# A change to a kernel

A Trainium2 kernel in raw Bass. Each change is traced through the code before it is run; then its result is given, and at the end why.

## The inputs

The reference program's inputs, by name, type and shape:

~~~text
x: float32 [2, 2048, 512]
ctx_768: float32 [2, 128, 384]
g_xattn: float32 [2]
g_ffn: float32 [2]
L0_xattn_Wq: float32 [512, 512]
L0_xattn_bq: float32 [512]
L0_xattn_Wkv: float32 [1024, 384]
L0_xattn_bkv: float32 [1024]
L0_xattn_Wo: float32 [512, 512]
L0_xattn_bo: float32 [512]
L0_ffn_w_router: float32 [512]
L0_ffn_W_qkv: float32 [1536, 512]
L0_ffn_W_out: float32 [512, 512]
L0_ffn_g1: float32 [512]
L0_ffn_g2: float32 [512]
L0_ffn_W1: float32 [1365, 512]
L0_ffn_W2: float32 [1365, 512]
L0_ffn_W3: float32 [512, 1365]
L1_xattn_Wq: float32 [512, 1024]
L1_xattn_Wk: float32 [384, 1024]
L1_xattn_Wv: float32 [384, 1024]
L1_xattn_Wo: float32 [1024, 512]
L1_xattn_bo: float32 [512]
L1_ffn_w1: float32 [2048, 512]
L1_ffn_conv_w: float32 [2048, 1, 3]
L1_ffn_conv_b: float32 [2048]
L1_ffn_w2: float32 [512, 2048]
~~~

## The kernel

This version passes the check below. Parts that the changes do not touch are left out, as marked.

~~~python
from contextlib import ExitStack, contextmanager
import numpy as np
import concourse.bass as bass
from concourse import mybir
ALU = mybir.AluOpType
ACT = mybir.ActivationFunctionType
AX = mybir.AxisListType
F32 = mybir.dt.float32
F32R = mybir.dt.float32r
BF16 = mybir.dt.bfloat16
I8 = mybir.dt.int8
I32 = mybir.dt.int32
P = 128
NB = 2
S = 2048
D = 512
KD = D // P
# ... lines 18 to 21 left out
TILE = 512
SUB = TILE // P
LAPS = S // TILE
STEPS = NB * LAPS
# ... lines 26 to 33 left out
MC = DH2 // P
BN = 6
LN_EPS = 1e-5
# ... lines 37 to 40 left out
def stage_semaphores(nc, prefix):
    handles = []
    def sem(name):
        handles.append(nc.alloc_semaphore(name=prefix + name))
        return handles[-1]
    yield sem
    nc.clear_and_free_semaphores(handles)
    nc.all_engine_barrier()
def need(eng, sem, value):
    if not (isinstance(value, int) and value <= 0):
        eng.wait_ge(sem, value)
# ... lines 52 to 54 left out
def run_steps(eng, step, ahead, front=1):
# ... lines 56 to 69 left out
def tile_view(x):
    return x.rearrange("(b n c p) d -> b n p c d", b=NB, c=SUB, p=P)
def constants(nc, ctx, io):
    c = {}
    def sb(name, shape, dt):
        c[name] = ctx.enter_context(nc.sbuf_tensor(name, shape, dt))
        return c[name]
    ident, identb = sb("ident", [P, P], F32), sb("identb", [P, P], BF16)
    ones = sb("ones", [P, P], F32)
    pick = sb("pick", [P, HG, P], BF16)
    half = sb("minus_half", [P, SUB], F32)
    graw, gates = sb("gates_raw", [P, 4], F32), sb("gates", [P, 4], F32)
    made, loaded = ctx.enter_context(nc.semaphore("const_made")), ctx.enter_context(nc.semaphore("gates_loaded"))
# ... lines 83 to 110 left out
def context_tensors(nc, ctx, L):
    sb = lambda n, s, d: ctx.enter_context(nc.sbuf_tensor(L["name"] + n, s, d))
    kh, kl = (sb(n, [P, L["inner"] // P, NB, CTX], F32R) for n in ("k_high", "k_low"))
    return kh, kl, sb("V", [P, NB, L["inner"]], F32)
class ContextStage:
    def __init__(self, nc, ctx, sem, io, L, kept_tensors, banks, side=None):
        sb = lambda n, s: ctx.enter_context(nc.sbuf_tensor(L["name"] + n, s, F32, side=side))
        inner, MT = L["inner"], L["inner"] // P
        self.io, self.L, self.banks = io, L, banks
        self.kh, self.kl, self.V = kept_tensors
        self.cT, self.wk, self.wv = sb("ctxT", [P, KC, NB * CTX]), sb("wk", [P, KC, inner]), sb("wv", [P, KC, inner])
        self.kT = sb("kT", [P, MT, NB, CTX])
        if L["bias"]:
            self.bk, self.bv = sb("bk", [P, MT]), sb("bv", [P, inner])
        self.loaded, self.made, self.kept_k, self.kept_v, self.high, self.low = (
            sem("kv_" + n) for n in ("loaded", "made", "kept_k", "kept_v", "high", "low"))
        self.MT, self.NV = MT, NB * (inner // TILE)
        self.n_loads = 5 if L["bias"] else 3
    def load(self, sp):
        rows = lambda x: x.rearrange("(k p) n -> p k n", p=P)
        io, L = self.io, self.L
# ... lines 132 to 173 left out
    def keep_v(self, act, parts=None):
# ... lines 175 to 185 left out
    sb = lambda n, s, d=F32: ctx.enter_context(nc.sbuf_tensor("S_" + n, s, d, side="right"))
# ... lines 187 to 193 left out
def narrow_attention(nc, io, cst, L, chosen):
    dh, inner = L["dh"], L["inner"]
    QT = inner // P
    name = L["name"]
    scale = float(dh) ** -0.5
    tg = cst["gates"][:, L["gate"]:L["gate"] + 1]
    tgf = cst["gates"][:, 2:3]
    CHUNKS = NB * NC
    SLOTS = GROUPS * STEPS
    with stage_semaphores(nc, name) as sem, ExitStack() as ctx, ExitStack() as main:
        sb = lambda n, s, d=F32: main.enter_context(nc.sbuf_tensor(name + n, s, d))
        keep = lambda n, s, d=F32: ctx.enter_context(nc.sbuf_tensor(name + n, s, d, side="right"))
        wo, wr = keep("wo", [P, QT, D]), keep("w_router", [P, D])
        R, N2 = ([keep(f"{n}{i}", [P, SUB, D]) for i in range(2)] for n in ("res", "xn2_"))
        oT_last = keep("oT1", [P, QT, TILE])
        junk = keep("junk", [P, D])
# ... lines 210 to 219 left out
        kh, kl, V = context_tensors(nc, main, L)
        wqh, wql = sb("wq_high", [P, KD, inner], F32R), sb("wq_low", [P, KD, inner], F32R)
        bq, bo = sb("bq", [P, QT]), sb("bo", [P, D])
        X = sb("x", [P, SUB, D])
# ... lines 224 to 226 left out
        oT = [sb("oT0", [P, QT, TILE]), oT_last]
        wq = oT_last[:, :, :].rearrange("p q n -> p (q n)").rearrange("p (k n) -> p k n", k=KD)
        pr = sb("probs", [P, HG, TILE])
        rz = sb("rz", [P, TILE])
        stats, mv = sb("stats", [P, SUB, BN]), sb("mv", [P, SUB, 2])
        var, rstd = sb("var", [P, SUB]), sb("rstd", [P, SUB])
# ... lines 233 to 236 left out
        SC = ctx.enter_context(nc.psum_tensor(name + "SC", [P, HG, TILE], F32))
        with ExitStack() as early:
            stage = ContextStage(nc, early, sem, io, L, (kh, kl, V), [SC[:, i, :] for i in range(HG)], side="right")
# ... lines 240 to 242 left out
        PJ = ctx.enter_context(nc.psum_tensor(name + "PJ", [P, TILE], F32))
        TX = ctx.enter_context(nc.psum_tensor(name + "TX", [P, KD, P], F32))
        OB = ctx.enter_context(nc.psum_tensor(name + "OB", [P, TILE], F32))
        ZB = ctx.enter_context(nc.psum_tensor(name + "ZB", [P, TILE], F32))
# ... lines 247 to 255 left out
        stored = [sem(f"stored{i}") for i in range(2)]
# ... lines 257 to 265 left out
        w_mm, fin, biased = sem("out_made"), sem("x_added"), sem("res_biased")
# ... lines 267 to 272 left out
        part, ranked, hots, found, id_kept, id_ok = (sem(n) for n in (
            "rank_parts", "ranked", "hot_ready", "tokens_found", "tokens_kept", "idx_ready"))
# ... lines 275 to 294 left out
        def store(sp, n):
            par = n % 2
            sp.wait_ge(p_xn, SUB * (n + 1))
            sp.dma_start(xn_dr[n // LAPS, n % LAPS], N2[par][:, :, :]).then_inc(stored[par], 16)
            sp.wait_ge(p_done, SUB * (n + 1))
            sp.dma_start(out_dr[n // LAPS, n % LAPS], R[par][:, :, :]).then_inc(stored[par], 16)
# ... lines 301 to 305 left out
            pool.tensor_tensor(rstd2[:, one_col], var2[:, one_col], cst["minus_half"][:, 0:1], ALU.pow).then_inc(p_rs, 1)
# ... lines 307 to 370 left out
        def project_out(pe, n, c, part, parts):
            if part == 0:
                pe.wait_ge(o_ok, QT * (n + 1))
            for k in range(part * QT // parts, (part + 1) * QT // parts):
                mm = pe.matmul(out_bank(n, c), oT[n % 2][:, k, c * P:(c + 1) * P], wo[:, k, :],
                               start=k == 0, stop=k == QT - 1)
            if part == parts - 1:
                mm.then_inc(w_mm, 1)
# ... lines 379 to 509 left out
                pool.tensor_tensor(rstd[:, :], var[:, :], cst["minus_half"][:, :], ALU.pow).then_inc(ln_rs, 1)
# ... lines 511 to 544 left out
            def keep_xT(n, c):
                act.wait_ge(x_tr, SUB * n + c + 1)
                need(act, x_lo, SUB * n + c - 1)
                act.activation(xt[c % 2][:, :, :], TX[:, :, :], ACT.Copy).then_inc(x_te, 1)
                act.wait_ge(x_te, SUB * n + c + 1)
                if c == 0:
                    need(act, q_mm, QT * n)
                act.activation(xh[:, :, c * P:(c + 1) * P], xt[c % 2][:, :, :], ACT.Copy).then_inc(x_hi, 1)
# ... lines 553 to 786 left out
        def finish(stage, prefetch):
            tiles = {SLOTS + 4: range(0, 3), SLOTS + 5: range(3, 4), SLOTS + 6: range(4, 6), SLOTS + 7: range(6, 9),
                     SLOTS + 8: range(9, stage.MT + stage.NV)}
            with nc.Block() as block:
# ... lines 791 to 835 left out
                def _(dve):
                    for s in range(SLOTS, VIRTUAL):
                        add_out(dve, s)
                        score(dve, s)
                        compare(dve, s)
                        choose(dve, s)
# ... lines 842 to 848 stand in the diff
    HT = P // dh
# ... lines 850 to 864 stand in the diff
        with ExitStack() as raw:
# ... lines 866 to 873 stand in the diff
        stats, mv = sb("stats", [P, SUB, BN]), sb("mv", [P, SUB, 2])
        var, rstd = sb("var", [P, SUB]), sb("rstd", [P, SUB])
        mx = sb("mx", [P, SUB, HG])
        m2 = sb("m2", [P, SUB, P], BF16)
        mT = sb("mT", [P, TILE], BF16)
        post = L["post"]
        if post == "route":
            wr = sb("w_router", [P, D])
            N2 = [sb(f"xn2_{i}", [P, SUB, D]) for i in range(2)]
            rt = [sb(f"router{i}", [P, SUB]) for i in range(2)]
# ... lines 884 to 906 stand in the diff
        sp_passed, dve_passed = sem("sp_passed"), sem("dve_passed")
        x_in, r_in = sem("x_in"), [sem(f"r_in{i}") for i in range(2)]
        wq_hi, wq_lo = sem("wq_high"), sem("wq_low")
        stored = [sem(f"stored{i}") for i in range(2)]
        wo_sc, wo_hi, wo_lo, bo_ok, m2z = (sem(n) for n in ("wo_scaled", "wo_high", "wo_low", "bo_scaled", "m2_zeroed"))
# ... lines 912 to 918 left out
        o_ok, o_hi, o_lo = sem("o_divided"), sem("oT_high"), sem("oT_low")
        z_ln, z_ex, z_t = sem("z_ln"), sem("rz_guess"), sem("z_times_guess")
        w_mm, fin, biased = sem("out_made"), sem("x_added"), sem("res_biased")
# ... lines 922 to 941 left out
        def unit(n, half, c):
            return UNITS * n + SUB * half + c
        block = ctx.enter_context(nc.Block())
        @block.sync
        def _(sp):
# ... lines 947 to 971 left out
            def store(lap, par):
                n = 2 * lap + par
                wait_apart(sp, p_done, SUB * (n + 1), sp_passed)
                sp.dma_start(out_dr[par, lap], R[par][:, :, :]).then_inc(stored[par], 16)
                if post == "route":
                    sp.dma_start(tile_view(io["xn2_d"])[par, lap], N2[par][:, :, :]).then_inc(stored[par], 16)
                    sp.dma_start(io["scores_d"].rearrange("(b n c p) -> b n p c", b=NB, c=SUB, p=P)[par, lap],
                                 rt[par][:, :], allow_slow_non_contiguous=True).then_inc(stored[par], 16)
                else:
                    sp.dma_start(padded_tile_view(io["xq_d"])[par, lap], N2[par][:, :, :]).then_inc(stored[par], 16)
                    sp.dma_start(io["rs_d"][:, 1:S + 1].rearrange("b (n c p) -> b n p c", c=SUB, p=P)[par, lap],
                                 rt[par][:, :], allow_slow_non_contiguous=True).then_inc(stored[par], 16)
            def step(lap, par):
                n = 2 * lap + par
                wait_apart(sp, stored[par], 48 * (lap + 1), sp_passed)
                sp.dma_start(R[par][:, :, :], x_dr[par, lap]).then_inc(r_in[par], 16)
                if not is_last(lap, par, 2):
                    wait_apart(sp, x_tr, SUB * (n + 2), sp_passed)
                    load_x(lap + 1, par)
# ... lines 991 to 999 stand in the diff
            if post == "quantise":
                pool.memset(zb, 0.0).then_inc(zeroed, 1)
                pool.memset(zf, 0.0).then_inc(zeroed, 1)
            def ln_rstd(n):
                pool.wait_ge(ln_var, n + 1)
                pool.tensor_tensor(rstd[:, :], var[:, :], cst["minus_half"][:, :], ALU.pow).then_inc(ln_rs, 1)
# ... lines 1006 to 1013 left out
            def post_rstd(n, c):
                pool.wait_ge(p_var, SUB * n + c + 1)
                pool.tensor_tensor(rstd2[:, c:c + 1], var2[:, c:c + 1], cst["minus_half"][:, 0:1], ALU.pow)\
                    .then_inc(p_rs, 1)
# ... lines 1018 to 1024 left out
            if stage:
                stage.low_k(pool)
            ln_rstd(1)
            pool.wait_ge(b_in, 48 if post == "route" else 32)
            pool.tensor_scalar(bo[:, :], bo[:, :], tg, None, ALU.mult).then_inc(bo_ok, 1)
            pool.wait_ge(bo_ok, 1)
# ... lines 1031 to 1037 stand in the diff
                for j in range(GROUPS):
                    turn_x = j == 1 and not last
# ... lines 1040 to 1058 left out
                    if not first:
                        for back, half, c, bank in out_units(lap, par, j):
# ... lines 1061 to 1068 stand in the diff
                act.wait_ge(x_tr, SUB * n + c + 1)
                need(act, x_lo, SUB * n + c - 1)
                act.activation(xt[c % 2][:, :, :], TX[:, :, :], ACT.Copy).then_inc(x_te, 1)
                act.wait_ge(x_te, SUB * n + c + 1)
                if c == 0:
                    need(act, q_mm, QT * n)
                act.activation(xh[:, :, c * P:(c + 1) * P], xt[c % 2][:, :, :], ACT.Copy).then_inc(x_hi, 1)
# ... lines 1076 to 1084 left out
            def guess_rz(n, j):
# ... lines 1086 to 1090 left out
                act.activation(rz[:, :], rz[:, :], ACT.Exp, scale=-1.0).then_inc(z_ex, 1)
            def split_wo(part):
                act.wait_ge(b_in, 48 if post == "route" else 32)
                for k in range(part * QT // 2, (part + 1) * QT // 2):
# ... lines 1095 to 1101 stand in the diff
                act.activation(oh[i][:, m, :], of[:, :] if QG == 1 else OB[:, :], ACT.Copy).then_inc(o_hi, 1)
            act.preload_act_table_set("natural_log_exp_and_others")
            for c in range(SUB):
                keep_xT(0, c)
# ... lines 1106 to 1156 left out
        def _(pe):
# ... lines 1158 to 1166 left out
            def project_q(n, m, bank=PJ, banks=1):
                pe.wait_ge(x_hi, SUB * (n + 1))
                pe.wait_ge(x_lo, SUB * (n + 1))
                need(pe, q_ev, QT * n + m + 1 - banks)
                for k in range(KD):
                    for w, x in ((wqh, xh), (wql, xh), (wqh, xl)):
# ... lines 1173 to 1182 stand in the diff
            def scores_for_max(n, par, j):
                pe.wait_ge(q_ev, QT * n + QG * (j + 1))
                for t in range(QG):
                    i = QG * j + t
                    for c in range(SUB):
                        toks = slice(c * P, (c + 1) * P)
# ... lines 1189 to 1218 left out
            def step(lap, par):
# ... lines 1220 to 1222 left out
                for j in range(GROUPS):
# ... lines 1224 to 1262 left out
                    more = j < GROUPS - 1 or not last
                    if more and (QG > 1 or first):
                        turn_maxima(GROUPS * n + j + 1)
# ... lines 1266 to 1272 stand in the diff
                                pe.wait_ge(z_r, GROUPS * n + j + 1)
# ... lines 1274 to 1277 left out
                        elif c == 2:
                            pe.wait_ge(x_te, SUB * STEPS if last else SUB * (n + 2))
# ... lines 1280 to 1293 stand in the diff
                        transpose_x(n + 1, 2)
                        transpose_x(n + 1, 3)
                    elif turn_x and QG == 1:
                        transpose_x(n + 1, 3)
# ... lines 1298 to 1308 stand in the diff
                dve.wait_ge(x_in, 16 * (n + 1))
                for c in range(SUB):
                    dve.bn_stats(stats[:, c, :], X[:, c, :]).then_inc(ln_st, 1)
# ... lines 1312 to 1321 left out
            def add_out(n, par, half, c, bank):
                u = unit(n, half, c)
                dve.wait_ge(w_mm, u + 1)
                if half == 0:
                    dve.wait_ge(biased, SUB * n + c + 1)
                else:
                    dve.wait_ge(fin, u + 1 - SUB)
                dve.tensor_tensor(R[par][:, c, :], bank, R[par][:, c, :], ALU.add).then_inc(fin, 1)
            def measure(n, par, c):
                dve.wait_ge(fin, unit(n, QG - 1, c) + 1)
                dve.bn_stats(st2[:, c, :], R[par][:, c, :]).then_inc(p_st, 1)
                wait_apart(dve, p_st, SUB * n + c + 1, dve_passed)
                dve.bn_aggr(mv2[:, c, :], st2[:, c, :]).then_inc(p_mv, 1)
                dve.wait_ge(p_mv, SUB * n + c + 1)
                dve.tensor_scalar(var2[:, c:c + 1], mv2[:, c, 1:2], LN_EPS, None, ALU.add).then_inc(p_var, 1)
# ... lines 1337 to 1420 left out
            def step(lap, par):
# ... lines 1422 to 1425 left out
                for j in range(GROUPS):
# ... lines 1427 to 1451 left out
                    if QG == 1 and not first and j:
                        finish(*back1, j - 1)
# ... lines 1454 to 1456 left out
                        low_o(n, j, 1)
# ... lines 1458 to 1467 stand in the diff
              x="x1_d", out="x3_d", post="quantise")
# ... lines 1469 to 1488 left out
WH = WP // 2
WW = DH2 * D // P // WH
def weight_buffers(nc, ctx, sem, mean):
    sb = lambda n, s, d=F32: ctx.enter_context(nc.sbuf_tensor("W_" + n, s, d))
    return {"raw": [sb(f"raw{i}", [P, WW]) for i in range(2)], "whole": [sb(f"whole{i}", [P, WW], BF16) for i in range(2)],
            "tot": sb("tot", [P, WP]), "sums": sb("sums", [P, 2]), "inv": sb("inv", [P, 2]), "mean": mean,
            "magic": sb("magic", [P, 1]),
            "loaded": [sem(f"w_loaded{i}") for i in range(2)], "stored": [sem(f"w_stored{i}") for i in range(2)],
            **{n: sem("w_" + n) for n in ("summed", "spread", "folded", "means", "inverse", "rounded", "capped",
                                          "ready", "magic_ok")}}
# ... lines 1499 to 1501 left out
        parts = DH2 // WW
# ... lines 1503 to 1518 left out
    dve.tensor_scalar(wb["mean"][:, :], wb["sums"][:, :], 1.0 / (DH2 * D), 1e-5, ALU.mult, ALU.max)\
# ... lines 1520 to 1527 left out
    raw = wb["raw"][i % 2][:, :]
# ... lines 1529 to 1538 left out
def choice_layer(nc, io, cst, context, mean, chosen, narrow, finish, banks):
    NS = NB * HALVES
    HD = D // H
    QT = D // P
    scale = float(HD) ** -0.5
    tgf = cst["gates"][:, 2:3]
    with stage_semaphores(nc, "C_") as sem, ExitStack() as ctx:
        sb = lambda n, s, d=F32: ctx.enter_context(nc.sbuf_tensor("C_" + n, s, d))
# ... lines 1547 to 1564 left out
        ss, rs = sb("ss", [P, NS]), sb("rs", [P, NS])
        PS = ctx.enter_context(nc.psum_tensor("C_PS", [P, 8, TILE], F32))
# ... lines 1567 to 1580 left out
            pool.tensor_tensor(rs[:, :], ss[:, :], cst["minus_half"][:, 0:NS], ALU.pow).then_inc(sc, 1)
# ... lines 1582 to 1587 left out
        stat, ve, sc, out, turned, kept = (sem("1" + n) for n in ("stat", "var", "rstd", "normed", "turned", "hT"))
        made, ev, q_low, kz_zero = sem("qkv_made"), sem("qkv_kept"), sem("q_low"), sem("kz_zeroed")
# ... lines 1590 to 1593 left out
        kT, V = kv[:, 0:QT, :], kv[:, QT:2 * QT, :]
# ... lines 1595 to 1643 left out
        oT = hT
# ... lines 1645 to 1649 left out
        OB, ZB, MB = PS[:, 4, 0:CAP], PS[:, 4, CAP:2 * CAP], 5
# ... lines 1651 to 1766 left out
        made, added, based = sem("o_made"), sem("o_added"), sem("o_based")
        stat, ve, sc, out, turned, kept = (sem("3" + n) for n in ("stat", "var", "rstd", "normed", "turned", "hT"))
# ... lines 1769 to 1870 left out
def shape_constants():
    i = np.arange(P)
    tok = np.zeros((P, NB * S // P, 2), np.float32)
    tok[:, :, 0], tok[:, :, 1] = np.arange(NB * S // P)[None, :], i[:, None]
# ... lines 1875 to 1877 left out
    return {"c_following": (i[None, :] >= i[:, None]).astype(np.float32), "c_tok": tok, "c_masks": masks,
# ... lines 1879 to 1885 stand in the diff
        MP, NBUF, LAG, FOLD = MC // 2, 4, 2, 4
        w1q, w2q = sb("w1q", [P, KD, DH2], BF16), sb("w2q", [P, MC, D], BF16)
        cw, cb = sb("cw", [P, MC, 3]), sb("cb", [P, MC])
        XQ = [sb(f"xq{i}", [P, SUB, D], BF16) for i in range(2)]
        XT = [sb(f"xT{i}", [P, KD, TILE], BF16) for i in range(2)]
        RS = [sb(f"rs{i}", [P, TILE]) for i in range(2)]
        R = [sb(f"res{i}", [P, SUB, D]) for i in range(2)]
        HQ, XH = sb("hq", [2 * STEPS, D], BF16), sb("xh", [P, KD, 2 * STEPS], BF16)
# ... lines 1894 to 1900 stand in the diff
        mg = sb("mean_gate", [P, 1])
        f2 = [sb(f"f2_{i}", [P, SUB]) for i in range(2)]
        pb = lambda n, s, d=F32: ctx.enter_context(nc.psum_tensor("E_" + n, s, d))
        HP, YT = pb("HP", [P, 2, 2, TILE]), pb("YT", [P, SUB, 2, P])
        SBK, OP = pb("SB", [P, TILE]), pb("OP", [P, TILE])
        TX = SBK[:, :].bitcast(BF16).rearrange("p (k n) -> p k n", n=TILE)
# ... lines 1907 to 1912 stand in the diff
        x_tr, x_te = sem("x_transposed"), sem("xT_ready")
        h_mm, h_s, h_halo = sem("h_made"), sem("h_scaled"), sem("h_edges")
        tl, ce, co, t0, t2, sil = (sem(n) for n in ("tap_left", "centre_even", "centre_odd", "taps_added", "tap_right", "silu"))
        y_tr, amk, a2_ok, un_ok, ru_ok, f_ok = (sem(n) for n in (
            "y_turned", "amax_pair", "token_max", "unit_ok", "ru_ok", "f_ok"))
        sp_mm, q8, qb, o_mm, o_ok = sem("ru_spread"), sem("y_int8"), sem("y_bf16"), sem("out_made"), sem("out_added")
        QUANT, CAST, OUT, ADD = (4, 5, 6, 7), (5, 6, 7, 0), (7, 1, 3, 5), (6, 0, 2, 4)
        r_dr, out_dr = tile_view(io["x3_d"]), tile_view(io["out"])
        xq_dr = padded_tile_view(io["xq_d"])
        left = io["xq_d"][:, 0:S, :].rearrange("b (n r) d -> b n r d", r=TILE)[:, :, 0, :]
        right = io["xq_d"][:, 2:S + 2, :].rearrange("b (n r) d -> b n r d", r=TILE)[:, :, TILE - 1, :]
# ... lines 1924 to 1928 left out
        def _(sp):
            def load_rows(n):
                sp.dma_start(XQ[n % 2][:, :, :], xq_dr[n % 2, n // 2]).then_inc(xq_in[n % 2], 16)
            def load_units(n):
                sp.dma_start(RS[n % 2][:, :], rs_c[n % 2, n // 2].to_broadcast([P, TILE])).then_inc(rs_in[n % 2], 16)
            def store(n):
                if n < STEPS - 1:
                    sp.wait_ge(o_ok, SUB * (n + 1))
                    sp.dma_start(out_dr[n % 2, n // 2], R[n % 2][:, :, :]).then_inc(stored[n % 2], 16)
                else:
# ... lines 1939 to 1955 stand in the diff
            for n in range(2, STEPS + 1):
                if n < STEPS:
                    sp.wait_ge(x_tr, 2 * (n - 1))
                    load_rows(n)
                    sp.wait_ge(h_s, MP * (n - 1))
# ... lines 1961 to 1971 left out
        def _(pe):
            identb, ident = cst["identb"], cst["ident"]
            def turn(n, half):
                need(pe, x_te, 2 * n + half)
                need(pe, q8, SUB * (n - 2))
                pe.wait_ge(xq_in[n % 2], 16 * (n // 2 + 1))
                for i, k in enumerate((2 * half, 2 * half + 1)):
                    for c in range(SUB):
                        mm = pe.transpose(TX[:, i, c * P:(c + 1) * P], XQ[n % 2][:, c, k * P:(k + 1) * P], identb[:, :])
                mm.then_inc(x_tr, 1)
# ... lines 1982 to 1988 left out
            def project_in(n, p):
# ... lines 1990 to 1993 left out
                for e in range(2):
                    m = 2 * p + e
                    for k in range(KD):
                        mm = pe.matmul(HP[:, i % 2, e, :], w1q[:, k, m * P:(m + 1) * P], XT[n % 2][:, k, :],
# ... lines 1998 to 2003 stand in the diff
                    mm = pe.matmul(OP[:, :], yb[:, k, c * P:(c + 1) * P], w2q[:, k, :], start=k == 0, stop=k == MC - 1)
                mm.then_inc(o_mm, 1)
# ... lines 2006 to 2012 left out
            def spread(n):
                pe.wait_ge(ru_ok, n + 1)
                pe.wait_ge(x_te, 2 * min(n + 3, STEPS))
                need(pe, q8, SUB * n)
# ... lines 2017 to 2040 stand in the diff
                    if 1 <= n <= STEPS and p == FOLD + 1:
                        spread(n - 1)
                    if p in OUT:
                        done = n - 1 if p == MP - 1 else n - 2
# ... lines 2045 to 2047 left out
        def _(pool):
            def halo(n, p):
                i, t = MP * n + p, n % 2 * LAPS + n // 2
# ... lines 2051 to 2056 stand in the diff
            halo(0, 0)
            for n in range(STEPS):
                for p in range(MP):
                    i = MP * n + p
# ... lines 2061 to 2072 left out
        def _(act):
            def keep_xT(n, half):
                act.wait_ge(x_tr, 2 * n + half + 1)
                act.activation(XT[n % 2][:, 2 * half:2 * half + 2, :], TX[:, :, :], ACT.Copy).then_inc(x_te, 1)
            def to_bf16(n, c):
                act.wait_ge(q8, SUB * n + c + 1)
                need(act, o_mm, SUB * (n - 1) + c + 1)
                toks = slice(c * P, (c + 1) * P)
                act.activation(yb[:, :, toks], y8[:, :, toks], ACT.Copy).then_inc(qb, 1)
            def products(n, p):
# ... lines 2083 to 2085 left out
                act.activation(U[i % 2][:, 1, :], hs[i % NBUF][:, 1, 1:TILE + 1], ACT.Copy,
                               scale=cw[:, 2 * p + 1, 1:2]).then_inc(co, 1)
# ... lines 2088 to 2093 stand in the diff
                act.activation(Y[n % 2][:, m, :], hs[i % NBUF][:, 1, 0:TILE], ACT.Identity,
                               bias=cb[:, m:m + 1], scale=cw[:, m, 0:1]).then_inc(tl, 1)
            def unit_out(n):
                act.wait_ge(un_ok, n + 1)
                need(act, o_ok, SUB * (n - 1))
                act.activation(f2[n % 2][:, :], un[:, :], ACT.Copy, scale=mg[:, :]).then_inc(f_ok, 1)
            def silu(i):
# ... lines 2101 to 2111 stand in the diff
                for p in range(MP):
                    i = MP * n + p
# ... lines 2114 to 2126 left out
        def _(dve):
            def scale(n, p):
                i = MP * n + p
                dve.wait_ge(h_mm, i + 1)
                if p == 0:
                    dve.wait_ge(rs_in[n % 2], 16 * (n // 2 + 1))
                need(dve, t2, 2 * (i - NBUF + 1))
                dve.tensor_tensor(hs[i % NBUF][:, :, 1:TILE + 1], HP[:, i % 2, :, :],
                                  RS[n % 2][:, :].rearrange("p (a t) -> p a t", a=1).to_broadcast([P, 2, TILE]),
                                  ALU.mult).then_inc(h_s, 1)
# ... lines 2137 to 2159 left out
            def quantise(n, c):
                dve.wait_ge(sp_mm, n + 1)
                need(dve, qb, SUB * (n - 1) + c + 1)
                toks = slice(c * P, (c + 1) * P)
                dve.tensor_tensor(y8[:, :, toks], Y[n % 2][:, :, toks],
                                  SBK[:, toks].rearrange("p (a t) -> p a t", a=1).to_broadcast([P, MC, P]),
                                  ALU.mult).then_inc(q8, 1)
            def add_out(n, c):
                dve.wait_ge(o_mm, SUB * n + c + 1)
                dve.wait_ge(r_in[n % 2], 16 * (n // 2 + 1))
                dve.wait_ge(f_ok, n + 1)
                dve.scalar_tensor_tensor(out=R[n % 2][:, c, :], in0=OP[:, :], scalar=f2[n % 2][:, c:c + 1],
                                         in1=R[n % 2][:, c, :], op0=ALU.mult, op1=ALU.add).then_inc(o_ok, 1)
# ... lines 2173 to 2178 stand in the diff
            dve.tensor_tensor(hh[:, :, :], hb, rsh[:, :].rearrange("p (a t) -> p a t", a=1)
                              .to_broadcast([P, MC, 2 * STEPS]), ALU.mult).then_inc(hh_ok, 1)
            for n in range(STEPS + 2):
                for p in range(MP):
# ... lines 2183 to 2194 left out
                    if p in ADD:
                        done = n - 1 if p == ADD[0] else n - 2
                        if 0 <= done < STEPS:
                            add_out(done, ADD.index(p))
_OUT_SHAPE = (NB, S, D)
def program(nc, io):
# ... lines 2201 to 2215 stand in the diff
    nc = _bacc.Bacc("TRN2", target_bir_lowering=False, num_devices=1)
# ... lines 2217 to 2229 left out
~~~

## The check

Each version is built for the chip and then run in the instruction-level simulator with its race detector on. The run must end, and the outputs must be finite and agree with the reference within bounds. A version can fail by a data race, a semaphore race, a deadlock, NaN or inf, wrong values, a read of memory that it has not written, or a refusal by the build. The simulator fills memory that was never written with NaN and refuses most reads of bytes that still belong to an earlier tile.

## Change 1, to the kernel above

~~~diff
--- before.py
+++ after.py
@@ -842,7 +842,8 @@
                     stage.low_k(dve)
         spare_banks = [SC[:, HG - 1, :], TXF, PJ[:, :]]
         yield finish, spare_banks
-def wide_attention(nc, io, cst, L, context=None):
+@contextmanager
+def wide_attention(nc, io, cst, L, context):
     dh, inner = L["dh"], L["inner"]
     QT = inner // P
     QG = QT // GROUPS
@@ -850,15 +851,16 @@
     name = L["name"]
     scale = float(dh) ** -0.5
     tg = cst["gates"][:, L["gate"]:L["gate"] + 1]
-    with stage_semaphores(nc, name) as sem, ExitStack() as ctx:
+    with stage_semaphores(nc, name) as sem, ExitStack() as kept, ExitStack() as ctx:
         sb = lambda n, s, d=F32: ctx.enter_context(nc.sbuf_tensor(name + n, s, d))
-        kh, kl, V = context or context_tensors(nc, ctx, L)
+        keep = lambda n, s, d=F32: kept.enter_context(nc.sbuf_tensor(name + n, s, d, side="right"))
+        kh, kl, V = context
         RING, OT = 2 * QG, QT // QG
         wqh, wql = sb("wq_high", [P, KD, inner], F32R), sb("wq_low", [P, KD, inner], F32R)
-        woh, wol = sb("wo_high", [P, QT, D], F32R), sb("wo_low", [P, QT, D], F32R)
+        woh, wol = ([make(f"wo_{part}{i}", [P, OT, D], F32R) for i, make in enumerate((sb, keep))] for part in ("high", "low"))
         bq, bo = sb("bq", [P, QT]), sb("bo", [P, D])
         X = sb("x", [P, SUB, D])
-        R = [sb(f"res{i}", [P, SUB, D]) for i in range(2)]
+        R = [make(f"res{i}", [P, SUB, D]) for i, make in enumerate((sb, keep))]
         xt = [sb(f"xT{i}", [P, KD, P]) for i in range(2)]
         xh, xl = sb("xT_high", [P, KD, TILE], F32R), sb("xT_low", [P, KD, TILE], F32R)
         qh, ql = sb("q_high", [P, RING, TILE], F32R), sb("q_low", [P, RING, TILE], F32R)
@@ -866,8 +868,8 @@
             sr = lambda n, s: raw.enter_context(nc.sbuf_tensor(name + n, s, F32))
             wq, wo = sr("wq_raw", [P, 2 * OT * TILE]), sr("wo_raw", [P, QT, D])
             wq = wq[:, 0:KD * inner].rearrange("p (k n) -> p k n", k=KD)
-        oT = sb("oT", [P, 2, 2, OT, TILE], F32R)
-        oh, ol = [oT[:, i, 0, :, :] for i in range(2)], [oT[:, i, 1, :, :] for i in range(2)]
+        oT = [make(f"oT{i}", [P, 2, OT, TILE], F32R) for i, make in enumerate((sb, keep))]
+        oh, ol = [oT[i][:, 0, :, :] for i in range(2)], [oT[i][:, 1, :, :] for i in range(2)]
         of = sb("o", [P, TILE]) if QG == 1 else None
         pr = sb("probs", [P, HG, TILE])
         rz = sb("rz", [P, TILE])
@@ -884,23 +886,22 @@
             junk = sb("junk", [P, D])
             tgf = cst["gates"][:, 2:3]
         else:
-            N2 = [sb(f"xq_{i}", [P, SUB, D], BF16) for i in range(2)]
+            N2 = [make(f"xq_{i}", [P, SUB, D], BF16) for i, make in enumerate((sb, keep))]
             N8, xn = sb("xq8", [P, D], I8), sb("xn2", [P, D])
             am = sb("amax", [P, SUB])
             ra = sb("ramax", [P, SUB])
-            rt = [sb(f"rs{i}", [P, SUB]) for i in range(2)]
+            rt = [make(f"rs{i}", [P, SUB]) for i, make in enumerate((sb, keep))]
             zb, zf = N2[1][0:1, 0, :], rt[1][0:1, 0:1]
             zeroed, edges = sem("zeroed"), sem("edges")
         st2, mv2 = sb("stats2", [P, SUB, BN]), sb("mv2", [P, SUB, 2])
         var2, rstd2 = sb("var2", [P, SUB]), sb("rstd2", [P, SUB])
         SC = ctx.enter_context(nc.psum_tensor(name + "SC", [P, HG, TILE], F32))
         PJ = ctx.enter_context(nc.psum_tensor(name + "PJ", [P, TILE], F32))
-        stage = None if context else ContextStage(nc, ctx, sem, io, L, (kh, kl, V), SC)
+        stage = None
         TX = ctx.enter_context(nc.psum_tensor(name + "TX", [P, KD, P], F32))
         OB = ctx.enter_context(nc.psum_tensor(name + "OB", [P, TILE], F32))
         ZB = ctx.enter_context(nc.psum_tensor(name + "ZB", [P, TILE], F32))
         first_banks = (PJ, OB, ZB)
-        last_banks = (ZB[:, :], PJ[:, :])
         TXF = TX[:, :, :].rearrange("p k n -> p (k n)")
         mps = SC[:, HG - 1, 0:TILE // 2].bitcast(BF16)
         w_in, b_in = sem("w_in"), sem("b_in")
@@ -991,9 +992,7 @@
                 if not (isinstance(lap, int) and n == 0):
                     store(lap - 1 + par, par ^ 1)
             run_steps(sp, step, 2)
-            store(LAPS - 1, 1)
-            for par in range(2):
-                sp.wait_ge(stored[par], 48 * (LAPS + 1))
+            sp.wait_ge(stored[0], 48 * (LAPS + 1))
         @block.gpsimd
         def _(pool):
             pool.memset(m2[:, :, :], 0.0).then_inc(m2z, 1)
@@ -1031,7 +1030,7 @@
             def low_wo(part):
                 for k in range(part * QT // 2, (part + 1) * QT // 2):
                     pool.wait_ge(wo_hi, k + 1)
-                    pool.tensor_tensor(wol[:, k, :], wo[:, k, :], woh[:, k, :].bitcast(F32), ALU.subtract).then_inc(wo_lo, 1)
+                    pool.tensor_tensor(wol[part][:, k % OT, :], wo[:, k, :], woh[part][:, k % OT, :].bitcast(F32), ALU.subtract).then_inc(wo_lo, 1)
             def step(lap, par):
                 n = 2 * lap + par
                 first, last = isinstance(lap, int) and n == 0, is_last(lap, par, 1)
@@ -1061,8 +1060,6 @@
                             if half == QG - 1:
                                 post_rstd(n + back, c)
             run_steps(pool, step, 2, front=2)
-            for c in range(SUB):
-                post_rstd(STEPS - 1, c)
         @block.scalar
         def _(act):
             def keep_xT(n, c):
@@ -1095,7 +1092,7 @@
                     act.activation(wo[:, k, :], wo[:, k, :], ACT.Copy, scale=tg).then_inc(wo_sc, 1)
                 for k in range(part * QT // 2, (part + 1) * QT // 2):
                     act.wait_ge(wo_sc, k + 1)
-                    act.activation(woh[:, k, :], wo[:, k, :], ACT.Copy).then_inc(wo_hi, 1)
+                    act.activation(woh[part][:, k % OT, :], wo[:, k, :], ACT.Copy).then_inc(wo_hi, 1)
             def high_o(n, par, j, t):
                 i, m = par if QG == 1 else j // 2, (QG * j + t) % OT
                 act.wait_ge(o_ok, QT * n + QG * j + t + 1)
@@ -1173,10 +1170,10 @@
                         mm = pe.matmul(bank[:, :], w[:, k, m * P:(m + 1) * P], x[:, k, :],
                                        start=k == 0 and x is xh and w is wqh, stop=k == KD - 1 and x is xl)
                 mm.then_inc(q_mm, 1)
-            def project_out(i, k0, c, bank, part, parts):
+            def project_out(i, half, c, bank, part, parts):
                 for k in range(part * OT // parts, (part + 1) * OT // parts):
                     for o, w in ((oh, woh), (oh, wol), (ol, woh)):
-                        mm = pe.matmul(bank, o[i][:, k, c * P:(c + 1) * P], w[:, k0 + k, :],
+                        mm = pe.matmul(bank, o[i][:, k, c * P:(c + 1) * P], w[half][:, k, :],
                                        start=k == 0 and o is oh and w is woh, stop=k == OT - 1 and o is ol)
                 if part == parts - 1:
                     mm.then_inc(w_mm, 1)
@@ -1266,7 +1263,7 @@
                     for u, (back, half, c, bank) in enumerate(units):
                         if first and j == 2 and u == 0 or not first and j == 0 and u == 0:
                             pe.wait_ge(wo_lo, QT)
-                        i, k0 = (par ^ 1, 0) if QG == 1 else (half, OT * half)
+                        i = par ^ 1 if QG == 1 else half
                         pe.wait_ge(o_lo, QT * (n + back) + OT * (half + 1))
                         if QG > 1:
                             if u == 0:
@@ -1280,14 +1277,14 @@
                         else:
                             pe.wait_ge(fin, unit(n - 1, 0, c))
                         if QG == 1:
-                            project_out(i, k0, c, bank, 0, 2)
+                            project_out(i, half, c, bank, 0, 2)
                             if turn_x:
                                 transpose_x(n + 1, 2)
                             if more:
                                 turn_maxima(GROUPS * n + j + 1)
-                            project_out(i, k0, c, bank, 1, 2)
+                            project_out(i, half, c, bank, 1, 2)
                         else:
-                            project_out(i, k0, c, bank, 0, 1)
+                            project_out(i, half, c, bank, 0, 1)
                             if turn_x:
                                 transpose_x(n + 1, 2 + u)
                     if turn_x and not units:
@@ -1298,11 +1295,6 @@
                     if QG > 1:
                         weigh(n, par, j, 1)
             run_steps(pe, step, 2, front=2)
-            pe.wait_ge(o_lo, QT * STEPS)
-            for c in range(SUB):
-                u = unit(STEPS - 1, QG - 1, c)
-                pe.wait_ge(fin, u if c == 0 else max(u - 1, unit(STEPS - 1, QG - 1, 0)))
-                project_out(1, OT * (QG - 1), c, last_banks[c % 2], 0, 1)
         @block.vector
         def _(dve):
             def ln_stats(n, lap, par):
@@ -1458,10 +1450,72 @@
                 if not first and QG == 1:
                     finish(*back1, SUB - 1)
             run_steps(dve, step, 2, front=2)
-            for c in range(SUB):
-                add_out(STEPS - 1, 1, QG - 1, c, last_banks[c % 2])
-                measure(STEPS - 1, 1, c)
-                finish(STEPS - 1, LAPS - 1, 1, c)
+        ctx.close()
+        yield LastTile(io, kept, (oh[1], ol[1]), (woh[1], wol[1]), R[1], N2[1], rt[1])
+class LastTile:
+    def __init__(self, io, kept, o, wo, res, xq, rs):
+        self.io, self.kept, self.o, self.wo, self.res, self.xq, self.rs = io, kept, o, wo, res, xq, rs
+    def prepare(self, sb, sem, half, banks):
+        self.half, self.banks = half, banks
+        self.xn, self.x8 = [sb(f"last_xn{i}", [P, D], F32) for i in range(2)], [sb(f"last_x8_{i}", [P, D], I8) for i in range(2)]
+        self.stats, self.mv = sb("last_stats", [P, SUB, BN], F32), sb("last_mv", [P, SUB, 2], F32)
+        self.var, self.rstd, self.am, self.inv = (sb("last_" + n, [P, SUB], F32) for n in ("var", "rstd", "amax", "inverse"))
+        self.made, self.added, self.measured, self.folded, self.var_ok, self.rstd_ok, self.normed, self.amax_ok = (
+            sem("last_" + n) for n in ("made", "added", "measured", "folded", "var", "rstd", "normed", "amax"))
+        self.unit_ok, self.inv_ok, self.int8, self.done, self.first_stored, self.stored = (
+            sem("last_" + n) for n in ("unit", "inverse", "int8", "done", "first_stored", "stored"))
+    def project(self, pe, c):
+        (oh, ol), (wh, wl) = self.o, self.wo
+        toks = slice(c * P, (c + 1) * P)
+        K = oh.shape[1]
+        for k in range(K):
+            for o, w in ((oh, wh), (oh, wl), (ol, wh)):
+                mm = pe.matmul(self.banks[c], o[:, k, toks], w[:, k, :], start=k == 0 and o is oh and w is wh,
+                               stop=k == K - 1 and o is ol)
+        mm.then_inc(self.made, 1)
+    def add_rows(self, dve, c):
+        dve.wait_ge(self.made, c + 1)
+        dve.tensor_tensor(self.res[:, c, :], self.banks[c], self.res[:, c, :], ALU.add).then_inc(self.added, 1)
+        dve.wait_ge(self.added, c + 1)
+        dve.bn_stats(self.stats[:, c, :], self.res[:, c, :]).then_inc(self.measured, 1)
+        dve.wait_ge(self.measured, c + 1)
+        dve.bn_aggr(self.mv[:, c, :], self.stats[:, c, :]).then_inc(self.folded, 1)
+        dve.wait_ge(self.folded, c + 1)
+        dve.tensor_scalar(self.var[:, c:c + 1], self.mv[:, c, 1:2], LN_EPS, None, ALU.add).then_inc(self.var_ok, 1)
+    def scale(self, pool, c):
+        pool.wait_ge(self.var_ok, c + 1)
+        pool.tensor_tensor(self.rstd[:, c:c + 1], self.var[:, c:c + 1], self.half, ALU.pow).then_inc(self.rstd_ok, 1)
+    def quantise(self, dve, c):
+        xn, unit, inv = self.xn[c % 2], self.rs[:, c:c + 1], self.inv[:, c:c + 1]
+        dve.wait_ge(self.rstd_ok, c + 1)
+        dve.tensor_scalar(xn[:, :], self.res[:, c, :], self.mv[:, c, 0:1], self.rstd[:, c:c + 1], ALU.subtract, ALU.mult)\
+           .then_inc(self.normed, 1)
+        dve.wait_ge(self.normed, c + 1)
+        dve.tensor_reduce(self.am[:, c:c + 1], xn[:, :], AX.X, ALU.max, apply_absolute_value=True).then_inc(self.amax_ok, 1)
+        dve.wait_ge(self.amax_ok, c + 1)
+        dve.tensor_scalar(unit, self.am[:, c:c + 1], 1e-5, 1.0 / 127, ALU.max, ALU.mult).then_inc(self.unit_ok, 1)
+        dve.wait_ge(self.unit_ok, c + 1)
+        dve.reciprocal(inv, unit).then_inc(self.inv_ok, 1)
+        dve.wait_ge(self.inv_ok, c + 1)
+        need(dve, self.done, c - 1)
+        dve.tensor_scalar(self.x8[c % 2][:, :], xn[:, :], inv, None, ALU.mult).then_inc(self.int8, 1)
+    def cast(self, act, c):
+        act.wait_ge(self.int8, c + 1)
+        act.activation(self.xq[:, c, :], self.x8[c % 2][:, :], ACT.Copy).then_inc(self.done, 1)
+    def store_first(self, sp):
+        sp.wait_ge(self.done, 1)
+        sp.dma_start(padded_tile_view(self.io["xq_d"])[NB - 1, LAPS - 1, :, 0], self.xq[:, 0, :]).then_inc(self.first_stored, 16)
+        sp.dma_start(self.unit_rows()[:, 0:1], self.rs[:, 0:1], allow_slow_non_contiguous=True).then_inc(self.first_stored, 16)
+    def unit_rows(self):
+        return self.io["rs_d"][:, 1:S + 1].rearrange("b (n c p) -> b n p c", c=SUB, p=P)[NB - 1, LAPS - 1]
+    def store_rest(self, sp):
+        sp.wait_ge(self.done, SUB)
+        sp.dma_start(tile_view(self.io["x3_d"])[NB - 1, LAPS - 1], self.res[:, :, :]).then_inc(self.stored, 16)
+        sp.dma_start(padded_tile_view(self.io["xq_d"])[NB - 1, LAPS - 1, :, 1:SUB], self.xq[:, 1:SUB, :]).then_inc(self.stored, 16)
+        sp.dma_start(self.unit_rows()[:, 1:SUB], self.rs[:, 1:SUB], allow_slow_non_contiguous=True).then_inc(self.stored, 16)
+        sp.wait_ge(self.stored, 48)
+    def wait_stored(self, eng):
+        eng.wait_ge(self.stored, 48)
 LAYER0 = dict(name="A_", dh=32, inner=512, bias=True, gate=0, wk="WkT0", wv="WvT0", wq="WqT0", wo="WoT0", bo="bo0",
               x="x", out="x1_d", post="route")
 LAYER1 = dict(name="D_", dh=64, inner=1024, bias=False, gate=1, wk="Wk1", wv="Wv1", wq="Wq1", wo="Wo1", bo="bo1",
@@ -1879,7 +1933,7 @@
             "c_places": np.arange(CAP, dtype=np.float32)[None, :]}
 def padded_tile_view(x):
     return x[:, 1:S + 1, :].rearrange("b (n c p) d -> b n p c d", c=SUB, p=P)
-def ternary_layer(nc, io, cst, mean):
+def ternary_layer(nc, io, cst, mean, last):
     tg = cst["gates"][:, 3:4]
     with stage_semaphores(nc, "E_") as sem, ExitStack() as ctx:
         sb = lambda n, s, d=F32: ctx.enter_context(nc.sbuf_tensor("E_" + n, s, d))
@@ -1894,7 +1948,7 @@
         rsq, rsh, hh = sb("rs_q", [2 * STEPS, 1]), sb("rs_halo", [P, 2 * STEPS]), sb("hh", [P, MC, 2 * STEPS])
         hs = [sb(f"hs{i}", [P, 2, TILE + 2]) for i in range(NBUF)]
         U = [sb(f"centre{i}", [P, 2, TILE]) for i in range(2)]
-        Y = [sb(f"y{i}", [P, MC, TILE]) for i in range(2)]
+        Y = [sb("y0", [P, MC, TILE])]
         y8, yb = sb("y8", [P, MC, TILE], I8), sb("yb", [P, MC, TILE], BF16)
         am = sb("am", [P, SUB, MP])
         a2, un, ru = sb("a2", [P, SUB]), sb("unit", [P, SUB]), sb("ru", [P, SUB])
@@ -1907,6 +1961,10 @@
         hb = YT[:, 0:2, :, :].rearrange("p c e x -> p (c e x)")[:, 0:MC * 2 * STEPS].rearrange("p (m t) -> p m t", t=2 * STEPS)
         ht = YT[:, 2, 0, 0:KD * STEPS].bitcast(BF16).rearrange("p (k t) -> p k t", t=2 * STEPS)
         hr = YT[:, 3, 0, 0:2 * STEPS]
+        last_banks = [OP[:, :], *(YT[:, i:i + 2, :, :].rearrange("p c e x -> p (c e x)") for i in (0, 2)), HP[:, 1, 1, :]]
+        last.prepare(sb, sem, cst["minus_half"][:, 0:1], last_banks)
+        last.kept.close()
+        Y.append(ctx.enter_context(nc.sbuf_tensor("E_y1", [P, MC, TILE], F32, side="right")))
         w1_in, w2_in, conv_in, cw_ok = sem("w1_in"), sem("w2_in"), sem("conv_in"), sem("taps_scaled")
         xq_in, rs_in, r_in, stored = ([sem(f"{n}{i}") for i in range(2)] for n in ("xq_in", "rs_in", "r_in", "stored"))
         hq_in, h_tr, xh_ok, hb_mm, hh_ok = sem("hq_in"), sem("h_turned"), sem("xh_ready"), sem("halo_made"), sem("halo_kept")
@@ -1939,17 +1997,23 @@
                     for c in range(SUB):
                         sp.wait_ge(o_ok, SUB * n + c + 1)
                         sp.dma_start(out_dr[n % 2, n // 2, :, c], R[n % 2][:, c, :]).then_inc(stored[n % 2], 16)
+            def load_edges(b, at, x, r):
+                sp.dma_start(HQ[at:at + LAPS, :], x[b]).then_inc(hq_in, 16)
+                sp.dma_start(rsq[at:at + LAPS, :], r[b], allow_slow_non_contiguous=True).then_inc(hq_in, 16)
             load_rows(0)
-            for b in range(NB):
-                for at, x, r in ((b * LAPS, left, rs_l), (STEPS + b * LAPS, right, rs_r)):
-                    sp.dma_start(HQ[at:at + LAPS, :], x[b]).then_inc(hq_in, 16)
-                    sp.dma_start(rsq[at:at + LAPS, :], r[b], allow_slow_non_contiguous=True).then_inc(hq_in, 16)
-            load_units(0)
             sp.dma_start(w1q[:, :, :], io["w1b_d"].rearrange("p (k n) -> p k n", k=KD)).then_inc(w1_in, 16)
             sp.dma_start(cw[:, :, :], io["conv_w"]).then_inc(conv_in, 16)
             sp.dma_start(cb[:, :], io["conv_b"]).then_inc(conv_in, 16)
+            load_units(0)
+            load_edges(0, 0, left, rs_l)
+            load_edges(0, STEPS, right, rs_r)
+            load_edges(1, LAPS, left, rs_l)
+            last.store_first(sp)
+            sp.wait_ge(last.first_stored, 32)
+            load_edges(1, STEPS + LAPS, right, rs_r)
             load_rows(1)
             load_units(1)
+            last.store_rest(sp)
             sp.dma_start(w2q[:, :, :], io["w2b_d"].rearrange("p (k n) -> p k n", k=MC)).then_inc(w2_in, 16)
             for n in range(2):
                 sp.dma_start(R[n][:, :, :], r_dr[n, 0]).then_inc(r_in[n], 16)
@@ -1998,6 +2062,7 @@
                                        start=k == 0, stop=k == KD - 1)
                 mm.then_inc(h_mm, 1)
             def project_out(n, c):
+                pe.wait_ge(w2_in, 16)
                 pe.wait_ge(qb, SUB * n + c + 1)
                 need(pe, o_ok, SUB * n + c)
                 for k in range(MC):
@@ -2017,24 +2082,30 @@
                 for c in range(SUB):
                     mm = pe.transpose(SBK[:, c * P:(c + 1) * P], ru[:, c:c + 1].to_broadcast([P, P]), ident[:, :])
                 mm.then_inc(sp_mm, 1)
-            for half in range(2):
-                turn(0, half)
-            pe.wait_ge(hq_in, 16 * 4 * NB)
-            for k in range(KD):
-                mm = pe.transpose(ht[:, k, :], HQ[:, k * P:(k + 1) * P], identb[0:2 * STEPS, 0:2 * STEPS])
-            pe.transpose(hr, rsq[:, 0:1].to_broadcast([2 * STEPS, P]), ident[0:2 * STEPS, 0:2 * STEPS]).then_inc(h_tr, 1)
+            def turn_edges():
+                pe.wait_ge(last.added, SUB)
+                pe.wait_ge(hq_in, 16 * 4 * NB)
+                for k in range(KD):
+                    pe.transpose(ht[:, k, :], HQ[:, k * P:(k + 1) * P], identb[0:2 * STEPS, 0:2 * STEPS])
+                pe.transpose(hr, rsq[:, 0:1].to_broadcast([2 * STEPS, P]), ident[0:2 * STEPS, 0:2 * STEPS]).then_inc(h_tr, 1)
+            for c in range(SUB):
+                last.project(pe, c)
+                if c in (1, 2):
+                    turn(0, c - 1)
             pe.wait_ge(w1_in, 16)
             for n in range(STEPS + 2):
                 for p in range(MP):
                     i = MP * n + p
                     if 0 <= i - FOLD - 1 < MP * STEPS:
                         turn_y(i - FOLD - 1)
+                    if i == 1:
+                        pe.wait_ge(last.added, SUB)
                     if n < STEPS:
                         project_in(n, p)
-                    if i == 0:
+                    if i == 1:
+                        turn_edges()
                         edges()
-                        pe.wait_ge(w2_in, 16)
-                    if i == 1:
+                    if i == FOLD:
                         pe.wait_ge(hh_ok, 1)
                     if n + 1 < STEPS and p in (1, 2):
                         turn(n + 1, p - 1)
@@ -2051,6 +2122,8 @@
                 need(pool, t2, 2 * (i - NBUF + 1))
                 pool.tensor_tensor(hs[i % NBUF][:, :, 0:TILE + 2:TILE + 1], hh[:, 2 * p:2 * p + 2, t:2 * STEPS:STEPS],
                                    cst["ones"][:, 0:4].rearrange("p (a t) -> p a t", a=2), ALU.mult).then_inc(h_halo, 1)
+            for c in range(SUB):
+                last.scale(pool, c)
             pool.wait_ge(cw_ok, 1)
             pool.wait_ge(conv_in, 32)
             pool.wait_ge(hh_ok, 1)
@@ -2088,6 +2161,8 @@
                 act.wait_ge(h_halo, i + 1)
                 if p == 0:
                     need(act, q8, SUB * (n - 1))
+                if i == MP:
+                    last.wait_stored(act)
                 act.activation(Y[n % 2][:, 2 * p, :], hs[i % NBUF][:, 0, 0:TILE], ACT.Copy,
                                scale=cw[:, 2 * p, 0:1]).then_inc(tl, 1)
                 m = 2 * p + 1
@@ -2101,11 +2176,15 @@
                 act.wait_ge(t2, 2 * i + 2)
                 y = Y[i // MP % 2][:, 2 * (i % MP):2 * (i % MP) + 2, :]
                 act.activation(y, y, ACT.Silu).then_inc(sil, 1)
-            for half in range(2):
-                keep_xT(0, half)
+            keep_xT(0, 0)
+            last.cast(act, 0)
+            keep_xT(0, 1)
+            last.cast(act, 1)
             act.wait_ge(h_tr, 1)
             act.activation(XH[:, :, :], ht, ACT.Copy).then_inc(xh_ok, 1)
             act.activation(rsh[:, :], hr, ACT.Copy).then_inc(xh_ok, 1)
+            for c in (2, 3):
+                last.cast(act, c)
             act.wait_ge(cw_ok, 2)
             act.wait_ge(conv_in, 32)
             for n in range(STEPS + 2):
@@ -2173,6 +2252,14 @@
             dve.wait_ge(conv_in, 32)
             dve.tensor_scalar(cw[:, :, :], cw[:, :, :], mean[:, 0:1], None, ALU.mult).then_inc(cw_ok, 1)
             dve.tensor_scalar(mg[:, :], mean[:, 1:2], tg, None, ALU.mult).then_inc(cw_ok, 1)
+            last.add_rows(dve, 0)
+            last.quantise(dve, 0)
+            last.add_rows(dve, 1)
+            last.add_rows(dve, 2)
+            last.quantise(dve, 1)
+            last.add_rows(dve, 3)
+            last.quantise(dve, 2)
+            last.quantise(dve, 3)
             dve.wait_ge(cw_ok, 1)
             dve.wait_ge(hb_mm, 1)
             dve.wait_ge(xh_ok, 2)
@@ -2201,15 +2288,16 @@
     with ExitStack() as ctx:
         cst = constants(nc, ctx, io)
         mean = ctx.enter_context(nc.sbuf_tensor("w_mean", [P, 2], F32))
-        right, narrow = ExitStack(), ExitStack()
+        right, narrow, wide = ExitStack(), ExitStack(), ExitStack()
         chosen = chosen_tensors(nc, right)
         finish, banks = narrow.enter_context(narrow_attention(nc, io, cst, LAYER0, chosen))
         with ExitStack() as kept:
             context = context_tensors(nc, kept, LAYER1)
             choice_layer(nc, io, cst, context, mean, chosen, narrow, finish, banks)
             right.close()
-            wide_attention(nc, io, cst, LAYER1, context)
-        ternary_layer(nc, io, cst, mean)
+            last = wide.enter_context(wide_attention(nc, io, cst, LAYER1, context))
+        ternary_layer(nc, io, cst, mean, last)
+        wide.close()
 def kernel(**inputs):
     import concourse.bacc as _bacc
     from concourse.bass_utils import run_bass_kernel_spmd as _run
~~~

### Trace

1. Hunks in order.
- `wide_attention` becomes a context manager taking `context`; new stack `kept` with right-side `keep`.
- `woh`, `wol`, `R`, `oT`, `N2`, `rt` are split: item 0 on the left through `sb`, item 1 on the right through `keep`. `stage` is None and `last_banks` goes.
- SP: the last `store` and the wait on `stored[1]` go. Pool: the last `post_rstd` loop goes.
- `wo` indices become `[part][:, k % OT, :]`; `project_out` takes `half`.
- PE and DVE tails are removed; `ctx.close()` then `yield LastTile(...)`.
- `LastTile` adds project, add_rows, scale, quantise, cast and the stores, with 14 semaphores.
- `ternary_layer` takes `last`; `Y[1]` moves to the right after `last.kept.close()`; `last_banks` uses OP, YT and HP[1,1]; edge loads, `turn_edges`, `w2_in` and `wait_stored` move or appear.
- `program` holds the `wide` stack across `ternary_layer`.

2. Shapes for LAYER1: inner 1024 gives QT = 8. `i, m = par if QG == 1 else j // 2, (QG * j + t) % OT`, with `oh` having two items, fits QG = 2, GROUPS = 4, OT = 4. Old `w[:, k0 + k, :]` with k0 = 4·half becomes `w[half][:, k, :]`. Writers put k = 0..3 in part 0 and k = 4..7 in part 1 through `k % OT`. So index 5 is part 1, row 1 on both sides, and the last tile's (oh[1], woh[1]) is the removed `project_out(1, OT * (QG - 1), ...)`. The indexing agrees.

3. Does SP still cover every store of wide? In step (3,1), `wait_apart(sp, stored[par], 48 * (lap + 1), ...)` demands 48·4 on `stored[1]` before R[1] is loaded. The removed store would have been its last 48. The same step issues `store(3, 0)`, and `stored[0]` is awaited at 48·5. That accounts for all remaining stores.

4. Space in the ternary layer at its fullest, just before `last.kept.close()`, in bytes per partition.
- w1q and w2q 32768; cw and cb 256; XQ and XT 16384; RS 4096; R 16384.
- HQ 1024, XH 128, rsq and rsh 68, hh 1024; hs 4·4112 = 16448; U 8192; Y0 32768; y8 8192; yb 16384; smalls 212. Sum 154328.
- last: 4096 + 1024 + 192 = 5312.
- kept: wo pair 16384, res1 8192, oT1 16384, xq_1 4096, rs1 16 = 45072.
- Total 204712, and the printed constants with HG = 4 add about 2.4 KB: about 207.1 KB against about 208 KiB (224 − 16 KiB, as the Trainium skill's SBUF page gives). It fits on the printed lines.

5. Y[1] takes 32768 bytes of the freed right side, where wo, res1 and part of oT1 still live. Could ACT write Y[1] too early? At i = MP, `last.wait_stored(act)` waits for 48, posted after `sp.wait_ge(self.done, SUB)`; `done` follows int8, amax, added and made, so every PE, DVE and DMA read is behind it. ACT's four casts come before that loop, so no cycle arises.

6. Now the wide layer's left side, where split tensors change what lies after them. The printed lines are
`wq, wo = sr("wq_raw", [P, 2 * OT * TILE]), sr("wo_raw", [P, QT, D])` inside `with ExitStack() as raw:`, and then, outside that block, the `oT` allocation. The raw bytes are therefore handed back and reused while `wq` and `wo` are still to be loaded and read.
- wq_raw: 2·4·512·4 = 16384 bytes. wo_raw: 8·512·4 = 16384 bytes.
- Before: `oT` [P,2,2,4,512] = 32768 bytes. It covered both exactly: i = 0 over wq_raw, i = 1 over wo_raw. The size `2 * OT * TILE` of wq_raw is exactly one `oT` half. Only late `oT` writes touched the bytes of `wo`.
- After: `oT0` is 16384 bytes on the left and covers wq_raw. `oT1` is on the right. The next left allocations begin where wo_raw began.

7. Which tensors now fall on wo_raw (offsets 0 to 16384)? pr 8192 → 8192; rz 2048 → 10240; stats 96, mv 32, var 16, rstd 16 → about 10400; mx 64 → about 10464; m2 4·128·2 = 1024 → about 11488; mT 1024 → about 12512; N8 512 and xn 2048 → about 15072; then am, ra, st2, mv2, var2, rstd2, all below 16384. No right-side tensor intervenes. The working buffers of the first step lie on the raw output weights.

8. Are their writes ordered with the load and the reads of `wo`? Pool's first instruction is `pool.memset(m2[:, :, :], 0.0).then_inc(m2z, 1)`, with no wait before it. `wo` is filled by a DMA counted on `b_in`, and ACT reads and rewrites it in `split_wo` after `act.wait_ge(b_in, ... 32)`; Pool reads it in `low_wo`. The printed memset waits on none of these. Does SP wait on `m2z` before that load? The SP load lines are left out, though the old layout gave no reason for it.

9. A second pair tests whether one unseen wait could save it. DVE's `dve.bn_stats(stats[:, c, :], X[:, c, :])` waits only on `x_in`, for tile 0 at the very start, and lands at offsets 10240 to 10336 of `wo`, that is k = 5. PE waits for `wo_lo` at QT only at `first and j == 2 and u == 0`, so the split is expected to be finished about the middle of the first step. Scores of j = 0 need `pr`, `rz`, `mx`, `m2` and `mT` before that. `pr` covers `wo[:, 0:4, :]` and `rz` covers k = 4. The old guard only had to protect the `oT` halves, and the hunk adds no wait for pr, stats or m2. An overlap of live data with no order is what remains; the weights would also be spoiled.

10. Would something fail earlier? The build has space for this, and the operands are legal: Pool reads only SBUF in `scale`, as the Trainium skill's PSUM rule demands. The earlier layers are unaltered. The ternary hand-over leans on the end of wide's Block for order, whose behaviour is not printed; that ranks below step 9.

11. Forecast: the wide layer is met first, and there unwaited writes (`m2`, `stats`, then `pr`) meet the DMA and ACT accesses of `wo` in the same bytes. The race detector is expected to report a data race. A refused read of `wo`, or wrong values, would follow from the same overlap if no race were reported.

Verdict before the run: it fails with a data race (chance of passing: 12 in 100).

### Result

The version failed with a data race.

~~~text
RaceCondition: Single-core race (core 0)
WRITE(D_mx) without proper synchronization with prior op WRITE(D_wo_raw) that updates D_b_in to 16, but this WRITE only waited on D_b_in >= 0 since its last clear or decrement (12 increments before that are not counted). The prior op is SDMA packets on HWDGE queue of SP (qSPDynamicHW) engines 0,1,2,3,4,5,6,7,8,9,10,11,12,13,14,15 (#110 on engine 0).
Prior Instruction I-7962 :  SP DMACopy out=[dt.float32@D_wo_raw_set:[[4096, 128], [512, 8], [1, 512]]] in=[dt.float32@in_Wo1_set:[[512, 128], [65536, 8], [1, 512]]] queue=qSPDynamicHW mode=Copy oob_is_err=True cce_op=AluOpType.bypass single_packet=False ant_dge_precooked=True  update:S[D_b_in]+=16
Current Instruction I-12201 : DVE TensorReduce wait:S[D_m_scores]>=1 out=[dt.float32@D_mx_set:[[16, 128], [1, 16]]] in=[dt.float32@D_SC_set:[[2048, 128], [128, 4], [512, 4], [1, 128]]] op=AluOpType.max axis=AxisListType.X  update:S[D_m_max]++1
~~~

## Trying a fix

Step 7 found it, placing `mx` over the bytes handed back by `wo_raw`. The current write is DVE's D_mx reduce, which waited on D_b_in >= 0. The prior write is SP's D_wo_raw DMA, which updates D_b_in to 16. Restoring `oT1` as `wo_raw`'s successor cures it.

~~~diff
--- before.py
+++ after.py
@@ -866,6 +866,6 @@
         qh, ql = sb("q_high", [P, RING, TILE], F32R), sb("q_low", [P, RING, TILE], F32R)
         with ExitStack() as raw:
-            sr = lambda n, s: raw.enter_context(nc.sbuf_tensor(name + n, s, F32))
-            wq, wo = sr("wq_raw", [P, 2 * OT * TILE]), sr("wo_raw", [P, QT, D])
+            sr = lambda n, s, side=None: raw.enter_context(nc.sbuf_tensor(name + n, s, F32, side=side))
+            wq, wo = sr("wq_raw", [P, 2 * OT * TILE]), sr("wo_raw", [P, QT, D], "right")
             wq = wq[:, 0:KD * inner].rearrange("p (k n) -> p k n", k=KD)
         oT = [make(f"oT{i}", [P, 2, OT, TILE], F32R) for i, make in enumerate((sb, keep))]
~~~

`wo_raw` and `oT1` both take 16384 bytes at the same place on the right, and `oT0` still covers `wq_raw`. Both pairings match the old layout, so its waits serve again, and `pr`, `mx` and `m2` leave the raw weights. The total after `raw` closes is unchanged. The remaining risk is the ternary hand-over, which this race kept from being reached: its order after wide's Block, the reused banks and the late `Y[1]`. Chance of passing: 83 in 100.

The patched version passed the check.

The run confirms the 16384-byte pairing of `wo_raw` with `oT1` under the check's race detector, and that the ternary hand-over, left untouched, also passes; the patched version was not run on a chip. Which waits put the first writes of `oT1` after the last read of `wo` cannot be read in full from the printed lines, so "its waits serve again" rests on the old layout and on this run. The patch cures the fault by placement: it adds no wait, keeps every split of the change and gives up no overlap. The one line of allocations that needed mending is the raw pair; the printed lines show no other such place.

## Why change 1 failed

The rule is that bytes handed back by a closed allocation may be written again only after the last use of the old tensor, and in raw Bass, between two engines or between a DMA and an engine's instruction, the kernel's own waits, drains or barriers must supply that order. It comes from the language's account of unsynchronized engines. Before the change, the `i = 1` half of `oT` alone took the bytes of `wo_raw`, so only its late writes had to be ordered.

A chip would be harmed too: the DMA and DVE write the same SBUF bytes with no semaphore between them, and the Trainium skill's overview calls unsynced concurrent access a real hazard.

The trace in hindsight. The forecast before the run was right. Steps 6 and 7 decided it: `wo_raw` no longer lies under `oT`, and the offsets of step 7 up to `mT` hold approximately.

Step 7 is false in its tail: it leaves out `xq_0`, which the failing version allocates on the left straight after `mT`. Those 4096 bytes run from about 12512 to about 16608, so `xq_0` crosses the end of `wo_raw` at 16384, and `N8`, `xn`, `am`, `ra`, `st2`, `mv2`, `var2` and `rstd2` lie beyond it. The forecast is not touched by this.

Step 8 rested on left-out SP load lines for `m2`, and step 9 on left-out lines for when `stats` is first written; step 11 then named `m2`, `stats` and `pr`. The report names `mx`, so the failing run settles the `mx` pair. Step 9 guessed from the PE wait on `wo_lo` when the split ends, and its "only" leaves out that wait's `not first and j == 0` case. Steps 4 and 10 left space and the ternary hand-over open; the patched version, which keeps the hand-over and the space total after `raw` closes, settles both for the check.

To carry over. When a tensor that reuses the bytes of a closed allocation is split or moved to the other side, add up the offsets again and see which tensors now lie on the old bytes and whether their first writes wait for the old users.
